# A change to a kernel

A Trainium2 kernel in raw Bass for eight cores. Each change is traced through the code before it is run; then its result is given, and at the end why.

## The inputs

From the reference program:

~~~python
kernel_name = 'mk_cond_resid_d4_seqx_r8_c6db6d'
~~~

The reference program's inputs, by name, type and shape, before any split over the cores:

~~~text
x: float32 [8, 128, 512]
itok_B_1_7: int32 [8]
itok_Bx16_0_63: int32 [8, 16]
itok_B_207_1644: int32 [8]
itok_B_0_2: int32 [8]
pos_BxS: int32 [8, 128]
itok_B_0_7: int32 [8]
mask_BxS_bf1: bool [8, 128]
L0_cond_weight: float32 [512, 512]
L0_cond_bias: float32 [512]
L0_cond_lora_a_weights: float32 [8, 16, 512]
L0_cond_lora_b_weights: float32 [8, 512, 16]
L0_cond_scaling_factors: float32 [8]
L1_cond_Wq: float32 [4096, 512]
L1_cond_Wk: float32 [1024, 512]
L1_cond_Wv: float32 [1024, 512]
L1_cond_Wo: float32 [512, 4096]
L1_cond_q_norm_w: float32 [128]
L1_cond_k_norm_w: float32 [128]
L1_cond_k_cache: float32 [64, 32, 8, 128]
L1_cond_v_cache: float32 [64, 32, 8, 128]
L2_cond_W: float32 [512, 512]
L2_cond_lora_A: float32 [5, 512, 32]
L2_cond_lora_B_w: float32 [512, 32]
L3_cond_wq: float32 [512, 4096]
L3_cond_wk: float32 [512, 1024]
L3_cond_wv: float32 [512, 1024]
L3_cond_wo: float32 [4096, 512]
L3_cond_aq: float32 [8, 512, 16]
L3_cond_bq: float32 [8, 16, 4096]
L3_cond_ak: float32 [8, 512, 16]
L3_cond_bk: float32 [8, 16, 1024]
L3_cond_av: float32 [8, 512, 16]
L3_cond_bv: float32 [8, 16, 1024]
L3_cond_ao: float32 [8, 4096, 16]
L3_cond_bo: float32 [8, 16, 512]
~~~

## The kernel

This version passes the check below. Parts that the changes do not touch are left out, as marked.

~~~python
from contextlib import ExitStack
import numpy as np
import concourse.bass as bass
from concourse import mybir
F32 = mybir.dt.float32
F32R = mybir.dt.float32r
I32 = mybir.dt.int32
U8 = mybir.dt.uint8
ALU = mybir.AluOpType
ACT = mybir.ActivationFunctionType
NCORES = 8
B, S, DM = 8, 128, 512
P = 128
CH = DM // P
HD = 128
HALF = HD // 2
G, HG = 8, 4
QW = HG * HD
KVW = 2 * HD
PW = QW + KVW
# ... lines 21 to 26 left out
GPG = 2
ADAPTERS0, ADAPTERS2, ADAPTERS3 = 8, 5, 8
RANK0, RANK2, RANK3 = 16, 32, 16
# ... lines 30 to 35 left out
EPS = 1e-6
MASKED1 = 1e30
FMAX = float(np.finfo(np.float32).max)
# ... lines 39 to 41 left out
PI_2 = round((TWO_PI - PI_1) * 2.0**21) / 2.0**21
PI_3 = TWO_PI - PI_1 - PI_2
SIN_MAX = 3.1415925
# ... lines 45 to 50 stand in the diff
    def __init__(self, hi, lo):
        self.hi, self.lo = hi, lo
    def __getitem__(self, key):
        return Pair(self.hi[key], self.lo[key])
class AttentionSems:
    def __init__(self, sem, layer):
        self.q_done = sem(layer + "_q_done")
        self.kv_done = sem(layer + "_kv_done")
        self.q_sb = sem(layer + "_q_sb")
        self.kv_sb = sem(layer + "_kv_sb")
        self.v_hi = sem(layer + "_v_hi")
        self.v_lo = sem(layer + "_v_lo")
        self.rope_a = sem(layer + "_rope_a")
        self.rope_b = sem(layer + "_rope_b")
        self.roped_done = sem(layer + "_roped_done")
# ... lines 66 to 76 left out
        self.o_sb = sem(layer + "_o_sb")
        self.out_done = sem(layer + "_out_done")
class CachedSems(AttentionSems):
# ... lines 80 to 85 stand in the diff
        self.vc_hi = sem(layer + "_vc_hi")
        self.vc_lo = sem(layer + "_vc_lo")
        self.summed = sem(layer + "_summed")
        self.scale_done = sem(layer + "_scale_done")
        self.scaled = sem(layer + "_scaled")
        self.pool_scaled = sem(layer + "_pool_scaled")
        self.x_added = sem(layer + "_x_added")
# ... lines 93 to 96 left out
class DenseSems:
    def __init__(self, sem, layer):
        self.a_in = sem(layer + "_a_in")
        self.a_hi = sem(layer + "_a_hi")
        self.a_split = sem(layer + "_a_split")
        self.b_in = sem(layer + "_b_in")
        self.low_done = sem(layer + "_low_done")
        self.low_sb = sem(layer + "_low_sb")
        self.sum_done = sem(layer + "_sum_done")
        self.x_added = sem(layer + "_x_added")
def build(nc, d, out):
    with ExitStack() as ctx:
        def sb(name, shape, dt=F32):
            return ctx.enter_context(nc.sbuf_tensor(name, shape, dt))
        def pair(name, shape):
            return Pair(sb(name + "_hi", shape, F32R), sb(name + "_lo", shape, F32R))
        def ps(name, width=512):
            return ctx.enter_context(nc.psum_tensor(name, [P, width], F32))
        def sem(name):
# ... lines 116 to 121 stand in the diff
        kv_st = sb("kv_st", [P, 2, CC, GPG * KVW])
        v = pair("v", [P, 2, NCH, HD])
        kT = pair("kT", [P, KEYS])
        qT = pair("qT", [P, QW])
        qT3 = sb("qT3", [P, QW])
        kT3 = sb("kT3", [P, HD])
        oT = sb("oT", [P, QW])
        probs = sb("probs", [P, HG, KEYS])
        pT = pair("pT", [P, 3, QW])
        qkv = sb("qkv", [P, PW])
        rope_a = sb("rope_a", [P, QW + HD])
        rope_b = sb("rope_b", [P, QW + HD])
        roped = sb("roped", [P, QW + HD])
        cos_q, sin_q, cos_k, sin_k, cos_3, sin_3 = (
            sb(n, [P, 1, HD]) for n in ("cos_q", "sin_q", "cos_k", "sin_k", "cos_3", "sin_3"))
# ... lines 137 to 142 left out
        fixed = sb("fixed", [P, 2 * N_ROWS + 1])
        rows = sb("rows", [P, N_ROWS], I32)
        pos = sb("pos", [P, 2])
        freqs = sb("freqs", [P, 2, HALF])
        ang = probs[:, 0, 0:2 * HALF]
        turns, part = (probs[:, 1, i * 4 * HALF:(i + 1) * 4 * HALF].rearrange("p (k e) -> p k e", k=2) for i in range(2))
        args = probs[:, 3, 0:4 * HALF].rearrange("p (k e) -> p k e", k=2)
        sines = sb("sines", [P, 2, 2, HALF])
        norm_w = sb("norm_w", [P, 4, HALF])
        norm_n = sb("norm_n", [P, 2, HALF])
        key_i = probs[:, 2, 0:CACHE].bitcast(I32)
        key_f = rope_b[:, 0:CACHE]
# ... lines 155 to 162 stand in the diff
        a3 = pair("a3", [P, CH, 2 * BLOCK])
        b_dense = sb("b_dense", [RANK2, DM + 1])
        lora_scale = b_dense[0:RANK0, DM:DM + 1]
        low = sb("low", [RANK2, S])
        low3_hi_q_kv = sb("low3_hi_q_kv", [2 * BLOCK, S], F32R)
        low3 = sb("low3", [STACK, 2, S], F32R)
# ... lines 169 to 174 left out
        warm = sb("warm", [P, 1])
        neg_half = sb("neg_half", [P, HG + 1])
        tp0, tp1, pq, po = ps("tp0"), ps("tp1"), ps("pq"), ps("po")
# ... lines 178 to 180 left out
        pkv = tp1[:, 0:KVW]
# ... lines 182 to 184 left out
        dense_ps = sc[0][:, 0:DM]
        low3_ps = tp0[0:2 * BLOCK, 0:S]
        flipped = [bank[:, 0:2 * S].rearrange("p (c s) -> p c s", c=2) for bank in (tp0, tp1)]
        small_in, fixed_in, x_in, const_in, attn_in = (sem(n) for n in (
            "small_in", "fixed_in", "x_in", "const_in", "attn_in"))
        bias_in, norms_in = sem("bias_in"), sem("norms_in")
        w_in_arrived = [sem(f"w_in_arrived{i}") for i in range(IN_SLOTS)]
        w_out_arrived = [[sem(f"w_out_arrived{i}_{h}") for h in range(HG)] for i in range(OUT_GROUPS)]
        w_in_hi, w_in_split = ([sem(f"{n}{c}") for c in range(CH)] for n in ("w_in_hi", "w_in_split"))
# ... lines 194 to 197 left out
        ident_made, rows_made, keys_made, half_made, dve_step = (sem(n) for n in (
            "ident_made", "rows_made", "keys_made", "half_made", "dve_step"))
        args_made, sines_made, cosines_made, tables_made, masks_made, mask3_made = (sem(n) for n in (
# ... lines 201 to 207 stand in the diff
        D0, A1, D2, A3 = DenseSems(sem, "d0"), CachedSems(sem, "a1"), DenseSems(sem, "d2"), AdaptedSems(sem, "a3")
        def out_arrived(m, h):
            return w_out_arrived[m % OUT_GROUPS][h], 16 * (m // OUT_GROUPS + 1)
        def in_width(n):
            return DM if n in (W0_AT, W2_AT) else PW
# ... lines 213 to 228 stand in the diff
            eng.wait_ge(w_in_arrived[slot], arrived)
            w = in_width(n)
# ... lines 231 to 237 stand in the diff
               .then_inc(w_in_split[c], 1)
        def wait_out_free(eng, m, h):
            used = m - OUT_GROUPS
            if used >= 0:
                A, g = (A1, used) if used < G else (A3, used - G)
                eng.wait_ge(A.out_done, HG * g + h + 1)
# ... lines 244 to 251 left out
        def kv_of(g, at, width):
            lo = (g % GPG) * KVW + at
            return kv_st[:, (g // GPG) % 2, :, lo:lo + width]
        def kv_arrived(g):
            return kv_in[(g // GPG) % 2], 16 * CC * (g // GPG // 2 + 1)
        block = ctx.enter_context(nc.Block())
        @block.sync
        def _(sp):
# ... lines 260 to 270 stand in the diff
                for h in range(HG):
                    wait_out_free(sp, m, h)
                    sp.dma_start(w_out[:, m % OUT_GROUPS, h, 0:DM], src[:, h]).then_inc(out_arrived(m, h)[0], 16)
            def place_b3(g):
                if g >= 2:
                    sp.wait_ge(A3.q_done, g - 1)
                    sp.wait_ge(A3.kv_done, g - 1)
                for i, part in enumerate((b3_lo, b3_hi, b3_hi)):
                    for below, lo, hi in ((0, 0, QW + HD), (RANK3, QW + HD, PW)):
# ... lines 280 to 301 stand in the diff
                    sp.wait_ge(b3_zeroed, 1)
                    place_b3(0)
                    place_b3(1)
                load_in(WQKV1_AT + g + 4)
                load_out(g + 1)
            load_in(WQKV3_AT + 3)
# ... lines 308 to 313 left out
            for half in range(2):
                at = slice(half * DM // 2, (half + 1) * DM // 2)
                sp.wait_ge(x_final, half + 1)
                sp.dma_start(out[:, at], x[:, at]).then_inc(out_stored, 16)
            sp.wait_ge(out_stored, 32)
        @block.tensor
        def _(pe):
# ... lines 321 to 324 left out
            def keep_warm(n):
                transposes([(po[:, 0:P], ident[:])] * n)
            def flip_x(added):
                for half in range(2):
                    if added is not None:
                        pe.wait_ge(added, half + 1)
                    transposes([(flipped[half][:, i], x[:, (2 * half + i) * P:(2 * half + i + 1) * P])
                                for i in range(2)]).then_inc(t_done, 1)
            def low_rank(bank, a, cols, last_of):
# ... lines 334 to 368 stand in the diff
                o_ps, kT_ps = (o_ps1, kT_ps1) if cached else (o_ps3, kT_ps3)
                def flip_cached(g):
                    pe.wait_ge(*kv_arrived(g))
                    k = kv_of(g, 0, HD)
# ... lines 373 to 379 stand in the diff
                            pe.wait_ge(low3_lo, 2)
                        pe.wait_ge(b3_placed[g % 2], B3_PLACED * (g // 2 + 1))
                        last = nc.tensor.matmul(pkv, low3[:, 1], b3[:, g % 2, QW:PW], start=False, stop=True)
                    last.then_inc(A.kv_done, 1)
# ... lines 384 to 392 stand in the diff
                            pe.wait_ge(low3_lo, 1)
                        pe.wait_ge(b3_placed[g % 2], B3_PLACED * (g // 2 + 1))
                        last = nc.tensor.matmul(pq[:], low3[:, 0], b3[:, g % 2, 0:QW], start=False, stop=True)
                    last.then_inc(A.q_done, 1)
                def low_ranks3():
                    pe.wait_ge(a3_split, 2)
                    for c in range(CH):
# ... lines 400 to 406 stand in the diff
                    pe.wait_ge(A.roped_done, 2 * g + 2)
                    if not cached:
                        pe.wait_ge(A.v_hi, g + 1)
                    transposes([(kT_ps, roped[:, QW:QW + HD])]).then_inc(A.qk_t, 1)
# ... lines 411 to 444 left out
                def times_v(g, c, chunks):
                    if c == 0:
                        if cached:
                            pe.wait_ge(A.q_sb, min(g + 2, G))
                            pe.wait_ge(A.vc_lo, g + 1)
                        pe.wait_ge(A.v_lo, g + 1)
                    pe.wait_ge(A.p_lo, chunks * g + c + 1)
                    three(o_ps, v[:, g % 2, c if cached else CC], pT[:, c % 3], c == 0, c == chunks - 1)\
# ... lines 453 to 458 stand in the diff
                    if not last:
                        project_kv(g + 1)
                    scores(g, [2, 3])
                    if not last:
                        project_q(g + 1)
# ... lines 464 to 472 left out
                    if not last:
                        pe.wait_ge(A.kv_sb, g + 2)
# ... lines 475 to 490 left out
                def step3(g):
# ... lines 492 to 509 left out
                            flip_k(g + 1)
                    if g > 0:
                        project_out(g - 1, [2, 3])
# ... lines 513 to 524 stand in the diff
                for g in range(G):
                    (step1 if cached else step3)(g)
                project_out(G - 1, range(HG))
            pe.wait_ge(ident_made, 2)
# ... lines 529 to 539 stand in the diff
                             is_transpose=True).then_inc(final_t, 1)
            pe.wait_ge(bo_in, 16)
            pe.wait_ge(final_sb, 1)
            for half in range(2):
                at = slice(half * DM // 2, (half + 1) * DM // 2)
                nc.tensor.matmul((tp1, pq)[half][:, 0:DM // 2], o_lowT, b_dense[0:RANK3, at], start=True, stop=True)\
                    .then_inc(final_sum, 1)
        @block.scalar
# ... lines 548 to 553 stand in the diff
                    copy(xT.hi[:, 2 * half:2 * half + 2], flipped[half]).then_inc(t_hi, 1)
            def low_of(D, rank, scale):
                act.wait_ge(D.low_done, 1)
                act.wait_ge(half_made, 1)
                copy(low[0:rank], tp1[0:rank, 0:S], scale=scale).then_inc(D.low_sb, 1)
            def take_kv(A, g):
                if g >= 1:
                    act.wait_ge(A.v_lo, g)
                act.wait_ge(A.kv_done, g + 1)
                copy(qkv[:, QW:PW], pkv).then_inc(A.kv_sb, 1)
                copy(v.hi[:, g % 2, CC, :], pkv[:, HD:KVW]).then_inc(A.v_hi, 1)
            def take_q(A, g):
                act.wait_ge(A.q_done, g + 1)
                copy(qkv[:, 0:QW], pq[:]).then_inc(A.q_sb, 1)
            def keys_hi(g):
                act.wait_ge(A1.kc_t, g + 1)
                copy(kT.hi[:, 0:CACHE], kcT_ps).then_inc(A1.kc_hi, 1)
            def values_hi(g):
                act.wait_ge(*kv_arrived(g))
                copy(v.hi[:, g % 2, 0:CC, :], kv_of(g, HD, HD)).then_inc(A1.vc_hi, 1)
# ... lines 574 to 579 left out
            def exp(A, g, h, width):
                act.wait_ge(A.masked, HG * g + h + 1)
                p = probs[:, h, 0:width]
                nc.scalar.activation(p, p, ACT.Exp, bias=neg_max[:, h:h + 1], scale=-1.0,
                                     accum_out=denom[:, h:h + 1]).then_inc(A.exp_done, 1)
# ... lines 585 to 592 left out
            def step1(g):
                last = g == G - 1
                between = g > 0 and not last
# ... lines 596 to 632 left out
                copy(oT[:], o_ps1).then_inc(A1.o_sb, 1)
# ... lines 634 to 636 left out
            def step3(g):
# ... lines 638 to 650 left out
                if 0 < g < G - 2:
                    in_hi(act, copy, WQKV3_AT + g + 2, 1)
                if not last:
                    take_flipped_q(A3, g + 1, qT3[:])
                    take_flipped_k(A3, g + 1, kT3[:], kT_ps3)
                if g + 3 < G:
                    in_hi(act, copy, WQKV3_AT + g + 3, 2)
# ... lines 658 to 687 stand in the diff
            for c in range(CH):
                in_hi(act, copy, WQKV3_AT, c)
            flip_hi(3)
            low_of(D2, RANK2, LORA_SCALING2)
            flip_hi(4)
# ... lines 693 to 712 left out
            copy(o_lowT, tp0[0:RANK3, 0:S]).then_inc(final_sb, 1)
        @block.vector
        def _(dve):
# ... lines 716 to 720 left out
                dve.wait_ge(dve_step, count[0])
            def lo_part(dst, src, hi_sem, value, lo_sem):
                dve.wait_ge(hi_sem, value)
# ... lines 724 to 730 stand in the diff
                lo_part(dst[:], st[:], D.a_hi, 1, D.a_split)
            def add_to_x(bank, added):
                for half in range(2):
                    at = slice(half * DM // 2, (half + 1) * DM // 2)
                    vec.tensor_tensor(x[:, at], x[:, at], bank[:, at], ALU.add).then_inc(added, 1)
            def add_sum(D):
                dve.wait_ge(D.sum_done, 1)
                add_to_x(dense_ps, D.x_added)
            def row_numbers():
                dve.wait_ge(small_in, 16)
                link(vec.tensor_copy(small_f[:], small[:]))
                dve.wait_ge(fixed_in, 16)
# ... lines 743 to 746 left out
            def turns_of_angles():
# ... lines 748 to 750 left out
                dve.wait_ge(const_in, 16)
# ... lines 752 to 759 left out
            def less_turns(i):
                link(vec.tensor_scalar(part, turns, (PI_1, PI_2, PI_3)[i], None, ALU.mult))
                both = ang.rearrange("p (o e) -> p o e", o=1).to_broadcast([P, 2, 2 * HALF])
                link(vec.tensor_tensor(args, both if i == 0 else args, part, ALU.subtract))
            def sine_arguments():
                link(vec.tensor_scalar(args[:, 1], args[:, 1], TWO_PI / 4, None, ALU.add))
                vec.tensor_scalar(args, args, SIN_MAX, -SIN_MAX, ALU.min, ALU.max).then_inc(args_made, 1)
# ... lines 767 to 774 left out
            def norm_weights():
                dve.wait_ge(norms_in, 16)
                link(vec.tensor_scalar(norm_w[:, 0:2], norm_w[:, 0:2], -SCALE, None, ALU.mult))
                vec.tensor_scalar(norm_n[:], norm_w[:].rearrange("p (t u) e -> p t u e", u=2)[:, :, 1, :],
                                  -1.0, None, ALU.mult).then_inc(norms_made, 1)
# ... lines 780 to 782 left out
            def cache_mask():
                vec.tensor_scalar(mask1[:, 0:CACHE], key_f, small_f[:, N_ROWS:N_ROWS + 1], MASKED1,
                                  ALU.is_ge, ALU.mult).then_inc(masks_made, 1)
            def token_mask():
                dve.wait_ge(attn_in, 16)
                vec.tensor_copy(mask3[:], attn_u8[:]).then_inc(mask3_made, 1)
# ... lines 789 to 796 left out
            def product(dst, src, at, table, lo, hi, n):
                view = lambda t, a: t[:, at:at + n * HD].rearrange("p (h e) -> p h e", e=HD)[:, :, a:a + hi - lo]
                return vec.tensor_tensor(view(dst, lo), view(qkv, src),
                                         table[:, :, lo:hi].to_broadcast([P, n, hi - lo]), ALU.mult)
            def norm_sums(g):
                dve.wait_ge(A1.q_sb, g + 1)
                for h in range(HG + 1):
                    if h == HG:
                        dve.wait_ge(A1.kv_sb, g + 1)
                    head = qkv[:, h * HD:(h + 1) * HD]
# ... lines 807 to 818 stand in the diff
                dve.wait_ge(A3.q_sb, g + 1)
                product(rope_a, 0, 0, cos_3, 0, HD, HG)
                product(rope_b, 0, 0, sin_3, HALF, HD, HG).then_inc(A3.rope_a, 1)
                dve.wait_ge(A3.rope_a, 2 * g + 1)
                dve.wait_ge(A3.rope_b, 2 * g + 1)
                vec.tensor_tensor(roped[:, 0:QW], rope_a[:, 0:QW], rope_b[:, 0:QW], ALU.add)\
                   .then_inc(A3.roped_done, 1)
                if between is not None:
                    between()
                dve.wait_ge(A3.kv_sb, g + 1)
                product(rope_a, 0, QW, cos_3, 0, HD, 1).then_inc(A3.rope_a, 1)
                dve.wait_ge(A3.rope_a, 2 * g + 2)
                dve.wait_ge(A3.rope_b, 2 * g + 2)
                vec.tensor_tensor(roped[:, QW:QW + HD], rope_a[:, QW:QW + HD], rope_b[:, QW:QW + HD], ALU.add)\
                   .then_inc(A3.roped_done, 1)
            def least1(g, h):
                dve.wait_ge(A1.score_done, HG * g + h + 1)
                halves = lambda t: t.rearrange("p (t k) -> p t k", t=2)
                vec.tensor_tensor_reduce(
                    out=halves(probs[:, h, :]), in0=halves(sc[h % 2][:])[:, :, 0:KH], in1=halves(mask1[:]),
                    scale=rstd[:, g % 2, h:h + 1], scalar=FMAX, op0=ALU.add, op1=ALU.min,
                    accum_out=neg_max[:, h:h + 1]).then_inc(A1.masked, 1)
            def step1(g):
                last = g == G - 1
                dve.wait_ge(A1.scale_done, g + 1)
# ... lines 844 to 875 left out
            def step3(g):
# ... lines 877 to 887 left out
                vec.tensor_tensor(p, p, recip[:].rearrange("p (h o) -> p h o", o=1).to_broadcast([P, HG, S]),
                                  ALU.mult).then_inc(A3.norm_done, 1)
# ... lines 890 to 893 left out
                if 0 < g < G - 2:
                    in_lo(dve, vec, WQKV3_AT + g + 2, 2)
                if g > 0:
                    p_lo(A3, g, 0, 1)
                if 0 < g < G - 2:
                    in_lo(dve, vec, WQKV3_AT + g + 2, 3)
# ... lines 900 to 936 stand in the diff
            for c in range(2, CH):
                in_lo(dve, vec, WQKV3_AT, c)
            dve.wait_ge(mask3_made, 2)
            vec.tensor_scalar(mask3[:], mask3[:], -1.0, FMAX, ALU.add, ALU.mult).then_inc(mask3_made, 1)
            add_sum(D2)
            flip_lo(4)
# ... lines 943 to 945 left out
            for m in range(2):
                at = slice(m * BLOCK, (m + 1) * BLOCK)
                vec.tensor_tensor(low3[2 * BLOCK:STACK, m], low3_ps[at], low3_hi_q_kv[at].bitcast(F32),
                                  ALU.subtract).then_inc(low3_lo, 1)
# ... lines 950 to 959 left out
            vec.tensor_copy(o_low[:], po2[:, DM - OH:OH]).then_inc(final_low, 1)
            vec.tensor_tensor(x[:, 0:OH], x[:, 0:OH], po[:, 0:OH], ALU.add)
            link(vec.tensor_tensor(x[:, OH:DM], x[:, OH:DM], po2[:, 0:DM - OH], ALU.add))
            for half in range(2):
                at = slice(half * DM // 2, (half + 1) * DM // 2)
                dve.wait_ge(final_sum, half + 1)
                vec.tensor_tensor(x[:, at], x[:, at], (tp1, pq)[half][:, 0:DM // 2], ALU.add).then_inc(x_final, 1)
        @block.gpsimd
        def _(pool):
            gp = nc.gpsimd
            def gather(dst, table, column, parts=P):
                return gp.indirect_dma_start(
                    dst, None, table, bass.IndirectOffsetOnAxis(rows[0:parts, column:column + 1], 0))
            def gather_kv(t, chunks=range(CC)):
                for c in chunks:
                    gather(kv_st[:, t % 2, c], d["kv"], ROW_KV + t * CC + c).then_inc(kv_in[t % 2], 16)
# ... lines 976 to 983 left out
            def tables3():
# ... lines 985 to 988 left out
                gp.tensor_copy(sin_3[:, 0, HALF:HD], sin3).then_inc(tables_made, 1)
            def split_values(g):
                pool.wait_ge(A1.vc_hi, g + 1)
                dst = v[:, g % 2, 0:CC, :]
                gp.tensor_tensor(dst.lo, kv_of(g, HD, HD), dst.hi.bitcast(F32), ALU.subtract).then_inc(A1.vc_lo, 1)
            def split_v(A, g):
                pool.wait_ge(A.v_hi, g + 1)
                dst = v[:, g % 2, CC, :]
                gp.tensor_tensor(dst.lo, qkv[:, QW + HD:PW], dst.hi.bitcast(F32), ALU.subtract).then_inc(A.v_lo, 1)
            def rope_part(at, n, sin, lo, hi):
                src = qkv[:, at:at + n * HD].rearrange("p (h e) -> p h e", e=HD)
# ... lines 1000 to 1005 stand in the diff
                    if n == 1:
                        pool.wait_ge(A1.kv_sb, g + 1)
                    rope_part(at, n, sin, 0, HALF)
                    rope_part(at, n, sin, HALF, HD).then_inc(A1.rope_b, 1)
                pool.wait_ge(A1.summed, (HG + 1) * (g + 1))
# ... lines 1011 to 1017 stand in the diff
                gp.tensor_tensor(roped[:, QW:QW + HD], roped[:, QW:QW + HD],
                                 rstd[:, g % 2, HG:HG + 1].to_broadcast([P, HD]), ALU.mult).then_inc(A1.roped_done, 1)
            def rope3(g):
                pool.wait_ge(A3.q_sb, g + 1)
                rope_part(0, HG, sin_3, 0, HALF).then_inc(A3.rope_b, 1)
                pool.wait_ge(A3.kv_sb, g + 1)
                rope_part(QW, 1, sin_3, 0, HALF)
                rope_part(QW, 1, sin_3, HALF, HD).then_inc(A3.rope_b, 1)
            def step1(g):
                last = g == G - 1
                if last:
                    pool.wait_ge(A1.recip_done, 2 * g + 1)
                    normalise(gp, 0, 2).then_inc(A1.pool_scaled, 1)
# ... lines 1031 to 1043 left out
                if g == G - 2:
                    pool.wait_ge(A1.kc_t, G)
                    pool.wait_ge(A1.vc_lo, G)
                    gather(b3_st, d["b3"], ROW_A3).then_inc(b3_in, 16)
# ... lines 1048 to 1050 left out
            def place_ao(g):
                used = g - OUT_GROUPS
# ... lines 1053 to 1066 left out
            def split_a3():
# ... lines 1068 to 1071 left out
                for to, at in places:
                    gp.tensor_copy(a3.hi[:, :, to], src[:, :, at]).then_inc(a3_hi, 1)
# ... lines 1074 to 1077 left out
            gp.memset(ident[:], 0.0).then_inc(ident_made, 1)
            pool.wait_ge(ident_made, 1)
            gp.affine_select(out=ident[:], in_=ident[:], compare_op=ALU.not_equal, fill=1.0, base=0,
                             pattern=[[-1, P]], channel_multiplier=1).then_inc(ident_made, 1)
            gp.memset(low[:], 1.0)
            gp.memset(neg_half[:], -0.5).then_inc(half_made, 1)
            gp.memset(mask1[:, CACHE:KEYS], 0.0).then_inc(masks_made, 1)
# ... lines 1085 to 1105 stand in the diff
                step1(g)
                if g == 4:
                    gather(a2_st[:], d["a2"], ROW_A2).then_inc(D2.a_in, 16)
                    gather(a3_st[:], d["a3"], ROW_A3).then_inc(a3_in, 16)
                if g == 5:
                    gather(ao_st[:].rearrange("p g w -> p (g w)"), d["ao3"], ROW_A3).then_inc(ao_in, 16)
                    tables3()
                    pool.wait_ge(mask3_made, 1)
                    gp.affine_select(out=mask3[:], in_=mask3[:], compare_op=ALU.is_ge, fill=0.0, base=0,
                                     pattern=[[-1, S]], channel_multiplier=1).then_inc(mask3_made, 1)
# ... lines 1116 to 1122 left out
            pool.wait_ge(D2.sum_done, 1)
            gather(b_dense[0:RANK3, 0:DM], d["bo3"], ROW_BO3, RANK3).then_inc(bo_in, 16)
# ... lines 1125 to 1133 left out
def kernel(**inputs):
# ... lines 1135 to 1147 left out
    half = np.arange(HALF, dtype=np.float32)
    freqs = np.stack([
# ... lines 1150 to 1152 left out
    fixed = np.zeros((P, 2 * N_ROWS + 1), np.float32)
# ... lines 1154 to 1211 left out
~~~

## The check

Each version is built for the chip and then run in the instruction-level simulator with its race detector on. The run must end, and the outputs must be finite and agree with the reference within bounds. A version can fail by a data race, a semaphore race, a deadlock, NaN or inf, wrong values, a read of memory that it has not written, or a refusal by the build. The simulator fills memory that was never written with NaN and refuses most reads of bytes that still belong to an earlier tile.

## Change 1, to the kernel above

~~~diff
--- before.py
+++ after.py
@@ -45,6 +45,7 @@
 ROUND = 1.5 * 2.0**23
 W0_AT, WQKV1_AT, W2_AT, WQKV3_AT = 0, 1, 1 + G, 2 + G
 IN_SLOTS, OUT_GROUPS = 8, 3
+FIRST_SPLIT = WQKV1_AT + 2
 ROW_A0, ROW_B0, ROW_A2, ROW_A3, ROW_BO3, ROW_KV = range(6)
 N_ROWS = ROW_KV + CC * G // GPG
 class Pair:
@@ -80,6 +81,8 @@
     def __init__(self, sem, layer):
         super().__init__(sem, layer)
         self.qk_lo = sem(layer + "_qk_lo")
+        self.k_added = sem(layer + "_k_added")
+        self.k_scale_done = sem(layer + "_k_scale_done")
         self.kc_t = sem(layer + "_kc_t")
         self.kc_hi = sem(layer + "_kc_hi")
         self.kc_lo = sem(layer + "_kc_lo")
@@ -116,6 +119,7 @@
             return ctx.enter_context(nc.semaphore(name))
         x = sb("x", [P, DM])
         xT = pair("xT", [P, CH, S])
+        xT_f = sb("xT_f", [P, CH, S])
         w_in_st = sb("w_in_st", [P, IN_SLOTS, PW])
         w_in = pair("w_in", [P, 2, CH, PW])
         w_out = sb("w_out", [P, OUT_GROUPS, HG, OW])
@@ -155,8 +159,7 @@
         sumsq = sb("sumsq", [P, HG + 1])
         rstd = sb("rstd", [P, 2, HG + 1])
         neg_max, denom, recip = (sb(n, [P, HG]) for n in ("neg_max", "denom", "recip"))
-        a0_st = sb("a0_st", [P, CH * RANK0])
-        a0 = pair("a0", [P, CH * RANK0])
+        a0 = sb("a0", [P, CH * RANK0])
         a2_st = sb("a2_st", [P, CH * RANK2])
         a2 = pair("a2", [P, CH * RANK2])
         a3_st = sb("a3_st", [P, CH * 3 * RANK3])
@@ -201,7 +204,8 @@
             "args_made", "sines_made", "cosines_made", "tables_made", "masks_made", "mask3_made"))
         norms_made, a3_zeroed, a3_hi, a3_split = (sem(n) for n in (
             "norms_made", "a3_zeroed", "a3_hi", "a3_split"))
-        t_done, t_hi, t_lo = sem("t_done"), sem("t_hi"), sem("t_lo")
+        t_done, t_f, t_hi, t_lo = sem("t_done"), sem("t_f"), sem("t_hi"), sem("t_lo")
+        x1_hi, x1_lo = sem("x1_hi"), sem("x1_lo")
         low3_done, low3_hi, low3_lo = sem("low3_done"), sem("low3_hi"), sem("low3_lo")
         final_low, final_t, final_sb, final_sum, x_final, out_stored = (sem(n) for n in (
             "final_low", "final_t", "final_sb", "final_sum", "x_final", "out_stored"))
@@ -213,16 +217,18 @@
         def in_slot(n, c):
             k = n * CH + c
             return k % IN_SLOTS, 16 * (k // IN_SLOTS + 1)
-        def wait_in_free(eng, n):
-            used = n - 2
-            if used < 0:
-                return
-            if used in (W0_AT, W2_AT):
-                eng.wait_ge((D0 if used == W0_AT else D2).sum_done, 1)
+        def wait_multiplied(eng, n):
+            if n in (W0_AT, W2_AT):
+                eng.wait_ge((D0 if n == W0_AT else D2).sum_done, 1)
             else:
-                A, g = (A1, used - WQKV1_AT) if used < W2_AT else (A3, used - WQKV3_AT)
+                A, g = (A1, n - WQKV1_AT) if n < W2_AT else (A3, n - WQKV3_AT)
                 eng.wait_ge(A.q_done, g + 1)
                 eng.wait_ge(A.kv_done, g + 1)
+        def split_count(n):
+            return n - FIRST_SPLIT + 1
+        def wait_in_free(eng, n):
+            if n - 2 >= FIRST_SPLIT:
+                wait_multiplied(eng, n - 2)
         def in_hi(eng, copy, n, c):
             slot, arrived = in_slot(n, c)
             wait_in_free(eng, n)
@@ -231,7 +237,7 @@
             copy(w_in.hi[:, n % 2, c, 0:w], w_in_st[:, slot, 0:w]).then_inc(w_in_hi[c], 1)
         def in_lo(eng, ops, n, c):
             slot, _ = in_slot(n, c)
-            eng.wait_ge(w_in_hi[c], n + 1)
+            eng.wait_ge(w_in_hi[c], split_count(n))
             w = in_width(n)
             ops.tensor_tensor(w_in.lo[:, n % 2, c, 0:w], w_in_st[:, slot, 0:w],
                               w_in.hi[:, n % 2, c, 0:w].bitcast(F32), ALU.subtract)\
@@ -260,11 +266,13 @@
             def load_in(n):
                 src = (d["w0"] if n == W0_AT else d["w2"] if n == W2_AT else
                        d["wqkv1"][n - WQKV1_AT] if n < W2_AT else d["wqkv3"][n - WQKV3_AT])
+                used = n - IN_SLOTS // CH
+                if 0 <= used < FIRST_SPLIT:
+                    wait_multiplied(sp, used)
                 for c in range(CH):
                     slot, _ = in_slot(n, c)
-                    k = n * CH + c - IN_SLOTS
-                    if k >= 0:
-                        sp.wait_ge(w_in_split[k % CH], k // CH + 1)
+                    if used >= FIRST_SPLIT:
+                        sp.wait_ge(w_in_split[c], split_count(used))
                     sp.dma_start(w_in_st[:, slot, 0:in_width(n)], src[:, c]).then_inc(w_in_arrived[slot], 16)
             def load_out(m):
                 src = d["wo1"][m] if m < G else d["wo3"][m - G]
@@ -280,22 +288,18 @@
                         at = i * BLOCK + below
                         sp.dma_start(b3[at:at + RANK3, g % 2, lo:hi].bitcast(F32),
                                      part[g * RANK3:(g + 1) * RANK3, lo:hi]).then_inc(b3_placed[g % 2], 16)
+            sp.dma_start(fixed[:], d["fixed"]).then_inc(fixed_in, 16)
             sp.dma_start(small[:], d["small"]).then_inc(small_in, 16)
-            sp.dma_start(fixed[:], d["fixed"]).then_inc(fixed_in, 16)
-            sp.dma_start(freqs[:], d["freqs"].to_broadcast([P, 2, HALF])).then_inc(const_in, 16)
-            sp.dma_start(x[:], d["x"]).then_inc(x_in, 16)
             load_in(W0_AT)
             sp.dma_start(b_dense[RANK0:RANK0 + 1, 0:DM], d["bias"]).then_inc(bias_in, 16)
             sp.dma_start(norm_w[:], d["norms"].to_broadcast([P, 4, HALF])).then_inc(norms_in, 16)
             load_in(WQKV1_AT)
+            load_in(WQKV1_AT + 1)
+            sp.dma_start(b_dense[0:RANK2, 0:DM], d["b2"]).then_inc(D2.b_in, 16)
             sp.dma_start(attn_u8[:], d["attn"].to_broadcast([P, S])).then_inc(attn_in, 16)
-            load_in(WQKV1_AT + 1)
-            sp.wait_ge(*kv_arrived(0))
+            load_out(0)
             load_in(WQKV1_AT + 2)
-            load_out(0)
             load_in(WQKV1_AT + 3)
-            sp.wait_ge(D0.sum_done, 1)
-            sp.dma_start(b_dense[0:RANK2, 0:DM], d["b2"]).then_inc(D2.b_in, 16)
             for g in range(G):
                 if g == G - 1:
                     sp.wait_ge(b3_split, 1)
@@ -334,35 +338,60 @@
                 for c in range(CH):
                     last = three(bank, a[:, cols(c)], xT[:, c], c == 0, c == CH - 1)
                 last.then_inc(last_of, 1)
+            def weigh_whole(bank, n, lo, hi, stop, flips=None, between=None):
+                for c in range(CH):
+                    slot, arrived = in_slot(n, c)
+                    if flips is not None:
+                        pe.wait_ge(t_f, 2 * flips - 1 + c // 2)
+                    pe.wait_ge(w_in_arrived[slot], arrived)
+                    last = nc.tensor.matmul(bank, xT_f[:, c], w_in_st[:, slot, lo:hi], start=(c == 0),
+                                            stop=stop and c == CH - 1)
+                    if c == CH - 2 and between is not None:
+                        between()
+                return last
             def weigh(bank, n, lo, hi, stop, flips=None, between=None):
                 for c in range(CH):
                     if flips is not None:
-                        pe.wait_ge(t_hi, 2 * flips - 1 + c // 2)
-                    pe.wait_ge(w_in_split[c], n + 1)
+                        pe.wait_ge(t_hi, 2 * (flips - 2) - 1 + c // 2)
+                    pe.wait_ge(w_in_split[c], split_count(n))
                     w = w_in[:, n % 2, c, lo:hi]
                     nc.tensor.matmul(bank, xT.hi[:, c], w.hi, start=(c == 0), stop=False)
                     nc.tensor.matmul(bank, xT.hi[:, c], w.lo, start=False, stop=False)
                 if flips is not None:
-                    pe.wait_ge(t_lo, 2 * flips)
+                    pe.wait_ge(t_lo, 2 * (flips - 2))
                 if between is not None:
                     between()
                 for c in range(CH):
                     last = nc.tensor.matmul(bank, xT.lo[:, c], w_in.hi[:, n % 2, c, lo:hi],
                                             start=False, stop=stop and c == CH - 1)
                 return last
-            def dense(D, n, a, rank, flips, rows_b):
+            def dense0():
                 def low_ranks():
-                    pe.wait_ge(D.a_split, 1)
-                    low_rank(tp1[0:rank, 0:S], a, lambda c: slice(c * rank, (c + 1) * rank), D.low_done)
-                weigh(dense_ps, n, 0, DM, False, flips, low_ranks)
-                pe.wait_ge(D.b_in, 16)
-                if rows_b > rank:
-                    pe.wait_ge(bias_in, 16)
-                    pe.wait_ge(half_made, 1)
-                pe.wait_ge(D.low_sb, 1)
-                nc.tensor.matmul(dense_ps, low[0:rows_b], b_dense[0:rows_b, 0:DM], start=False, stop=True)\
-                    .then_inc(D.sum_done, 1)
-                flip_x(D.x_added)
+                    pe.wait_ge(D0.a_in, 16)
+                    for c in range(CH):
+                        last = nc.tensor.matmul(tp1[0:RANK0, 0:S], a0[:, c * RANK0:(c + 1) * RANK0], xT_f[:, c],
+                                                start=(c == 0), stop=(c == CH - 1))
+                    last.then_inc(D0.low_done, 1)
+                weigh_whole(dense_ps, W0_AT, 0, DM, False, 1, low_ranks)
+                pe.wait_ge(D0.b_in, 16)
+                pe.wait_ge(bias_in, 16)
+                pe.wait_ge(half_made, 1)
+                pe.wait_ge(D0.low_sb, 1)
+                nc.tensor.matmul(dense_ps, low[0:RANK0 + 1], b_dense[0:RANK0 + 1, 0:DM], start=False, stop=True)\
+                    .then_inc(D0.sum_done, 1)
+                keep_warm(4)
+                flip_x(D0.x_added)
+                keep_warm(5)
+            def dense2():
+                def low_ranks():
+                    pe.wait_ge(D2.a_split, 1)
+                    low_rank(tp1[0:RANK2, 0:S], a2, lambda c: slice(c * RANK2, (c + 1) * RANK2), D2.low_done)
+                weigh(dense_ps, W2_AT, 0, DM, False, 3, low_ranks)
+                pe.wait_ge(D2.b_in, 16)
+                pe.wait_ge(D2.low_sb, 1)
+                nc.tensor.matmul(dense_ps, low[0:RANK2], b_dense[0:RANK2, 0:DM], start=False, stop=True)\
+                    .then_inc(D2.sum_done, 1)
+                flip_x(D2.x_added)
                 keep_warm(5)
             def attention(A, cached):
                 first_in, first_out = (WQKV1_AT, 0) if cached else (WQKV3_AT, G)
@@ -373,7 +402,13 @@
                     transposes([(kcT_ps[:, c * P:(c + 1) * P], k[:, c]) for c in range(CC)])\
                         .then_inc(A.kc_t, 1)
                 def project_kv(g):
-                    last = weigh(pkv, first_in + g, QW, PW, cached)
+                    n = first_in + g
+                    if n < FIRST_SPLIT:
+                        if g == 0:
+                            pe.wait_ge(t_f, 4)
+                        last = weigh_whole(pkv, n, QW, PW, True)
+                    else:
+                        last = weigh(pkv, n, QW, PW, cached)
                     if not cached:
                         if g == 0:
                             pe.wait_ge(low3_hi, 5)
@@ -384,9 +419,12 @@
                 def project_q(g):
                     if cached and g >= 2:
                         pe.wait_ge(A.o_sb, g - 1)
-                    flips = None if g > 0 else 2 if cached else 4
-                    last = weigh(pq[:], first_in + g, 0, QW, cached, flips,
-                                 low_ranks3 if g == 0 and not cached else None)
+                    n = first_in + g
+                    if n < FIRST_SPLIT:
+                        last = weigh_whole(pq[:], n, 0, QW, True)
+                    else:
+                        last = weigh(pq[:], n, 0, QW, cached, 4 if n == WQKV3_AT else None,
+                                     low_ranks3 if n == WQKV3_AT else None)
                     if not cached:
                         if g == 0:
                             pe.wait_ge(low3_hi, 3)
@@ -400,7 +438,7 @@
                         last = three(low3_ps, a3[:, c], xT[:, c], c == 0, c == CH - 1)
                     last.then_inc(low3_done, 1)
                 def flip_q(g):
-                    pe.wait_ge(A.roped_done, 2 * g + 1)
+                    pe.wait_ge(A.roped_done, 2 if cached and g == 0 else 2 * g + 1)
                     transposes([(qT_ps[:, h * P:(h + 1) * P], roped[:, h * HD:(h + 1) * HD])
                                 for h in range(HG)]).then_inc(A.qk_t, 1)
                 def flip_k(g):
@@ -453,6 +491,9 @@
                         .then_inc(A.pv_done, 1)
                 def step1(g):
                     last = g == G - 1
+                    if g == 1:
+                        pe.wait_ge(x1_hi, 1)
+                        pe.wait_ge(x1_lo, 1)
                     pe.wait_ge(A.qk_lo, 2 * g + 2)
                     pe.wait_ge(A.kc_lo, g + 1)
                     scores(g, [0, 1])
@@ -513,12 +554,15 @@
                     times_v(g, 0, 1)
                     if g == 0:
                         flip_k(g + 1)
-                project_q(0)
-                project_kv(0)
                 if cached:
-                    keep_warm(8)
+                    project_kv(0)
                     flip_cached(0)
-                keep_warm(6)
+                    project_q(0)
+                    keep_warm(16)
+                else:
+                    project_q(0)
+                    project_kv(0)
+                    keep_warm(6)
                 flip_q(0)
                 flip_k(0)
                 keep_warm(12)
@@ -529,11 +573,11 @@
             keep_warm(14)
             pe.wait_ge(x_in, 16)
             flip_x(None)
-            keep_warm(4)
-            dense(D0, W0_AT, a0, RANK0, 1, RANK0 + 1)
+            keep_warm(12)
+            dense0()
             attention(A1, True)
             flip_x(A1.x_added)
-            dense(D2, W2_AT, a2, RANK2, 3, RANK2)
+            dense2()
             attention(A3, False)
             pe.wait_ge(final_low, 1)
             nc.tensor.matmul(tp0[0:RANK3, 0:S], o_low[:], ident[:], start=True, stop=True,
@@ -548,6 +592,10 @@
         def _(act):
             def copy(o, i, **kw):
                 return nc.scalar.activation(o, i, ACT.Copy, **kw)
+            def flip_whole(n):
+                for half in range(2):
+                    act.wait_ge(t_done, 2 * n - 1 + half)
+                    copy(xT_f[:, 2 * half:2 * half + 2], flipped[half]).then_inc(t_f, 1)
             def flip_hi(n):
                 for half in range(2):
                     act.wait_ge(t_done, 2 * n - 1 + half)
@@ -658,30 +706,24 @@
                     in_hi(act, copy, WQKV3_AT + g + 3, 3)
                 act.wait_ge(A3.pv_done, g + 1)
                 copy(oT[:], o_ps3).then_inc(A3.o_sb, 1)
-            flip_hi(1)
-            for c in range(2, CH):
-                in_hi(act, copy, W0_AT, c)
-            for c in range(CH):
-                if c == 2:
-                    act.wait_ge(D0.b_in, 16)
-                    low_of(D0, RANK0, lora_scale)
-                if c < 2:
-                    act.wait_ge(w_in_split[c], 1)
-                in_hi(act, copy, WQKV1_AT, c)
-            flip_hi(2)
+            act.dma_start(x[:], d["x"]).then_inc(x_in, 16)
+            act.dma_start(freqs[:], d["freqs"].to_broadcast([P, 2, HALF])).then_inc(const_in, 16)
+            flip_whole(1)
             act.wait_ge(args_made, 1)
             nc.scalar.activation(sines[:].rearrange("p k l e -> p k (l e)"), args, ACT.Sin).then_inc(sines_made, 1)
-            in_hi(act, copy, WQKV1_AT + 1, 0)
+            act.wait_ge(half_made, 1)
+            nc.scalar.activation(warm[:], neg_half[:, 0:1], ACT.Exp)
+            act.wait_ge(D0.b_in, 16)
+            low_of(D0, RANK0, lora_scale)
+            flip_whole(2)
+            take_kv(A1, 0)
+            keys_hi(0)
+            act.wait_ge(t_f, 4)
+            copy(xT.hi[:], xT_f[:]).then_inc(x1_hi, 1)
+            values_hi(0)
             take_q(A1, 0)
-            in_hi(act, copy, WQKV1_AT + 1, 2)
-            take_kv(A1, 0)
-            nc.scalar.activation(warm[:], neg_half[:, 0:1], ACT.Exp)
-            keys_hi(0)
-            in_hi(act, copy, WQKV1_AT + 1, 3)
             take_flipped_q(A1, 0, qT.hi[:])
             take_flipped_k(A1, 0, kT.hi[:, CACHE:KEYS], kT_ps1)
-            in_hi(act, copy, WQKV1_AT + 1, 1)
-            values_hi(0)
             in_hi(act, copy, WQKV1_AT + 2, 2)
             for g in range(G):
                 step1(g)
@@ -724,7 +766,7 @@
                 vec.tensor_tensor(dst.lo, src, dst.hi.bitcast(F32), ALU.subtract).then_inc(lo_sem, 1)
             def flip_lo(n):
                 for half in range(2):
-                    lo_part(xT[:, 2 * half:2 * half + 2], flipped[half], t_hi, 2 * n - 1 + half, t_lo)
+                    lo_part(xT[:, 2 * half:2 * half + 2], flipped[half], t_hi, 2 * (n - 2) - 1 + half, t_lo)
             def split_a(D, st, dst):
                 dve.wait_ge(D.a_in, 16)
                 vec.tensor_copy(dst.hi[:], st[:]).then_inc(D.a_hi, 1)
@@ -807,12 +849,34 @@
                     vec.tensor_tensor_reduce(
                         out=rope_a[:, h * HD:(h + 1) * HD], in0=head, in1=head, scale=1.0 / HD, scalar=EPS,
                         op0=ALU.mult, op1=ALU.add, accum_out=sumsq[:, h:h + 1]).then_inc(A1.summed, 1)
+            def norm_sum0(h, scratch):
+                head = qkv[:, h * HD:(h + 1) * HD]
+                vec.tensor_tensor_reduce(
+                    out=scratch, in0=head, in1=head, scale=1.0 / HD, scalar=EPS,
+                    op0=ALU.mult, op1=ALU.add, accum_out=sumsq[:, h:h + 1]).then_inc(A1.summed, 1)
+            def rope_k0():
+                dve.wait_ge(A1.kv_sb, 1)
+                norm_sum0(HG, qT3[:, 0:HD])
+                product(rope_a, 0, QW, cos_k, 0, HD, 1).then_inc(A1.rope_a, 1)
+                dve.wait_ge(A1.rope_a, 1)
+                dve.wait_ge(A1.rope_b, 1)
+                vec.tensor_tensor(roped[:, QW:QW + HD], rope_a[:, QW:QW + HD], rope_b[:, QW:QW + HD], ALU.add)\
+                   .then_inc(A1.k_added, 1)
+            def rope_q0():
+                dve.wait_ge(A1.q_sb, 1)
+                product(rope_a, 0, 0, cos_q, 0, HD, HG)
+                product(rope_b, 0, 0, sin_q, HALF, HD, HG).then_inc(A1.rope_a, 1)
+                dve.wait_ge(A1.rope_a, 2)
+                dve.wait_ge(A1.rope_b, 2)
+                vec.tensor_tensor(roped[:, 0:QW], rope_a[:, 0:QW], rope_b[:, 0:QW], ALU.add).then_inc(A1.roped_done, 1)
+                for h in range(HG):
+                    norm_sum0(h, oT[:, h * HD:(h + 1) * HD])
             def rope1(g):
                 dve.wait_ge(A1.summed, (HG + 1) * (g + 1))
                 product(rope_a, 0, 0, cos_q, 0, HD, HG)
                 product(rope_a, 0, QW, cos_k, 0, HD, 1).then_inc(A1.rope_a, 1)
             def rope_sum1(g):
-                dve.wait_ge(A1.rope_a, g + 1)
+                dve.wait_ge(A1.rope_a, g + 2)
                 dve.wait_ge(A1.rope_b, 2 * g + 2)
                 vec.tensor_tensor(roped[:], rope_a[:], rope_b[:], ALU.add).then_inc(A1.roped_done, 1)
             def rope3(g, between=None):
@@ -900,37 +964,25 @@
             row_numbers()
             turns_of_angles()
             key_numbers()
-            for c in range(2):
-                in_hi(dve, vec.tensor_copy, W0_AT, c)
-                in_lo(dve, vec, W0_AT, c)
-            for c in range(2, CH):
-                in_lo(dve, vec, W0_AT, c)
-            flip_lo(1)
-            split_a(D0, a0_st, a0)
-            less_turns(0)
-            in_lo(dve, vec, WQKV1_AT, 0)
-            less_turns(1)
+            for i in range(3):
+                less_turns(i)
+            sine_arguments()
             cache_mask()
-            add_sum(D0)
-            less_turns(2)
-            sine_arguments()
-            in_lo(dve, vec, WQKV1_AT, 3)
-            flip_lo(2)
             norm_weights()
             tables()
             dve.wait_ge(cosines_made, 1)
-            token_mask()
-            norm_sums(0)
-            rope1(0)
-            rope_sum1(0)
-            in_lo(dve, vec, WQKV1_AT + 1, 2)
+            add_sum(D0)
+            rope_k0()
             keys_lo(0)
+            rope_q0()
             q_lo(0)
             k_lo(0)
-            in_lo(dve, vec, WQKV1_AT + 1, 3)
+            dve.wait_ge(x1_hi, 1)
+            vec.tensor_tensor(xT.lo[:], xT_f[:], xT.hi[:].bitcast(F32), ALU.subtract).then_inc(x1_lo, 1)
             for g in range(G):
                 step1(g)
             split_a(D2, a2_st, a2)
+            token_mask()
             dve.wait_ge(A1.out_done, HG * G)
             add_to_x(po[:], A1.x_added)
             flip_lo(3)
@@ -1000,6 +1052,21 @@
                 dst = rope_b[:, at:at + n * HD].rearrange("p (h e) -> p h e", e=HD)
                 return gp.tensor_tensor(dst[:, :, lo:hi], src[:, :, HALF - lo:HALF - lo + HALF],
                                         sin[:, :, lo:hi].to_broadcast([P, n, HALF]), ALU.mult)
+            def rope0():
+                pool.wait_ge(A1.kv_sb, 1)
+                rope_part(QW, 1, sin_k, 0, HALF)
+                rope_part(QW, 1, sin_k, HALF, HD).then_inc(A1.rope_b, 1)
+                pool.wait_ge(A1.summed, 1)
+                gp.tensor_tensor(rstd[:, 0, HG:HG + 1], sumsq[:, HG:HG + 1], neg_half[:, 0:1], ALU.pow)\
+                  .then_inc(A1.k_scale_done, 1)
+                pool.wait_ge(A1.k_scale_done, 1)
+                pool.wait_ge(A1.k_added, 1)
+                gp.tensor_tensor(roped[:, QW:QW + HD], roped[:, QW:QW + HD],
+                                 rstd[:, 0, HG:HG + 1].to_broadcast([P, HD]), ALU.mult).then_inc(A1.roped_done, 1)
+                pool.wait_ge(A1.q_sb, 1)
+                rope_part(0, HG, sin_q, 0, HALF).then_inc(A1.rope_b, 1)
+                pool.wait_ge(A1.summed, HG + 1)
+                gp.tensor_tensor(rstd[:, 0, 0:HG], sumsq[:, 0:HG], neg_half[:, 0:HG], ALU.pow).then_inc(A1.scale_done, 1)
             def rope1(g):
                 pool.wait_ge(A1.q_sb, g + 1)
                 for at, n, sin in ((0, HG, sin_q), (QW, 1, sin_k)):
@@ -1011,7 +1078,7 @@
                 gp.tensor_tensor(rstd[:, g % 2, :], sumsq[:], neg_half[:], ALU.pow).then_inc(A1.scale_done, 1)
                 if g > 1:
                     pool.wait_ge(A1.rope_b, 2 * g + 2)
-                    pool.wait_ge(A1.rope_a, g + 1)
+                    pool.wait_ge(A1.rope_a, g + 2)
                     gp.tensor_tensor(roped[:], rope_a[:], rope_b[:], ALU.add).then_inc(A1.roped_done, 1)
                 pool.wait_ge(A1.scale_done, g + 1)
                 pool.wait_ge(A1.roped_done, 2 * g + 1)
@@ -1085,21 +1152,17 @@
             pool.wait_ge(half_made, 1)
             gp.iota(key_i, pattern=[[1, CACHE]], base=0, channel_multiplier=0).then_inc(keys_made, 1)
             pool.wait_ge(rows_made, 1)
-            gather(a0_st[:], d["a0"], ROW_A0).then_inc(D0.a_in, 16)
+            gather(a0[:], d["a0"], ROW_A0).then_inc(D0.a_in, 16)
             gather(b_dense[0:RANK0], d["b0"], ROW_B0, RANK0).then_inc(D0.b_in, 16)
             gather_kv(0)
-            for c in range(1, 3):
-                in_lo(pool, gp, WQKV1_AT, c)
             for t in (a3.hi, a3.lo):
                 gp.memset(t[:].bitcast(F32), 0.0).then_inc(a3_zeroed, 1)
             gp.memset(b3[:].bitcast(F32), 0.0).then_inc(b3_zeroed, 1)
             sines1()
             pool.wait_ge(tables_made, 1)
             pool.wait_ge(masks_made, 2)
-            rope1(0)
+            rope0()
             split_v(A1, 0)
-            for c in range(2):
-                in_lo(pool, gp, WQKV1_AT + 1, c)
             split_values(0)
             gather_kv(1)
             for g in range(G):
~~~

### Trace

1. The diff, in order.
 - Constants and semaphores: `FIRST_SPLIT` = 3, `k_added`, `k_scale_done`, `t_f`, `x1_hi`, `x1_lo`.
 - SBUF: `xT_f` is new (2 KiB per partition). `a0_st` and the `a0` pair become one fp32 `a0`.
 - `wait_multiplied` is new; `split_count`, `wait_in_free` and `in_lo` count splits from n=3.
 - sp: `load_in` waits, and the order of the first loads. `x` and `freqs` move to the ACT queue.
 - PE: `weigh_whole`, `dense0`, `dense2`, `project_kv`, `project_q`, the `flip_q` wait, the waits in `step1(1)`, the prologue order.
 - ACT: `flip_whole`, a new prologue, the `x1_hi` copy.
 - DVE: `flip_lo` counts, `norm_sum0`, `rope_k0`, `rope_q0`, the `rope_sum1` wait, a new prologue, and `token_mask()` moved below the `step1` loop.
 - Pool: `rope0`, a `rope_a` wait of g+2, `in_lo` calls removed, direct gather into `a0`.

2. Do the staging slots stay safe without splits? n=0 fills slots 0-3 and n=1 slots 4-7. n=2 has used=0 and waits `D0.sum_done` 1. n=3 has used=1 and waits `q_done` 1 and `kv_done` 1. n=4 waits for 2 of each. n=5 has used=3 and waits `w_in_split[c]` at `split_count(3)` = 1. PE reads n=0, 1 and 2 directly with `weigh_whole`, so each reload follows its last reader.

3. Is the first `w_in` use free? n=3 takes half 1 and n=4 half 0. Neither half was written before, so `wait_in_free` may skip both. n=5 waits `wait_multiplied(3)`, which is `q_done` 3 and `kv_done` 3. The first `w_in_hi[c]` increment is n=3's, and `split_count(3)` is 1, so these counts agree.

4. Is `b_dense` overwritten early by `b2`? The sp queue has just issued `load_in(WQKV1_AT + 1)`, which waits `D0.sum_done` 1. The matmul that reads `b_dense` makes that increment. `lora_scale` is column DM, outside the `b2` write, and ACT reads it before `low_sb`. Closed.

5. Flip counts. `flip_whole(1)` waits `t_done` 1 and 2 and gives `t_f` 1 and 2. `flip_whole(2)` waits 3 and 4 and gives 3 and 4. `flip_hi(3)` waits `t_done` 5 and 6 and gives `t_hi` 1 and 2. For flips=3, `weigh` waits `2 * (flips - 2) - 1 + c // 2`, which is 1 and 2. For flips=4 it waits 3 and 4, with `t_lo` 4. `low_ranks` in `dense0` writes tp1 at c=2, after `t_f` 2, so ACT has left flipped[1]. `project_kv(0)` writes tp1 after `t_f` 4.

6. Who writes `xT` for n=3? ACT copies `xT_f` into `xT.hi` (`x1_hi`) and DVE writes `xT.lo` (`x1_lo`). PE first reads them in `step1(1)` through `project_kv(2)`, after waiting on both. `step1(0)` projects n=2 from `xT_f`. Closed.

7. First rope. `rope_a` gets 1 from `rope_k0` and 2 from `rope_q0`, then g=1 brings 3. `rope_sum1(1)` waits g+2 = 3. Pool gives `rope_b` 1 for k and 2 for q. DVE writes `rope_b` columns HALF:HD of each q head and Pool 0:HALF, disjoint. `roped_done` rises once from Pool and once from DVE, and PE's `flip_q(0)` and `flip_k(0)` both wait for 2. The DVE read of `sin_q` follows `rope_b` 1, which Pool raises after `sines1()` and its `tables_made` wait; the body of `sines1` is left out.

8. Scratch in `norm_sum0`: `qT3[:, 0:HD]` and `oT`. Pool waits `summed` 5, then raises `scale_done` 1, on which DVE `step1(0)` waits. ACT writes `oT` only after that step's `pv_done`. `sumsq` columns 0:HG are ready at `summed` 5, and the HG column at 1. Closed.

9. Can the new prologue stall? Pool needs `kv_sb` 1, which needs `kv_done` 1, `t_f` 4 and `D0.x_added`. None of these needs `rope0`. ACT's `values_hi(0)` needs `kv_arrived(0)`, gathered by Pool before its `a3` and `b3` memsets. PE's `flip_q(0)` needs `q_sb` 1, and ACT reaches `take_q` after `keys_hi(0)`, which PE's `flip_cached(0)` feeds before `project_q(0)`. It moves.

10. Does moving `token_mask()` leave its consumer fed? It is the producer of the first increment: `vec.tensor_copy(mask3[:], attn_u8[:]).then_inc(mask3_made, 1)`. DVE now issues it after `for g in range(G): step1(g)` and after `split_a(D2, a2_st, a2)`. The Pool consumer is inside its own loop: after `step1(g)`, under `if g == 5:`, stands `pool.wait_ge(mask3_made, 1)`, followed by the `affine_select` that makes the second increment. The remaining increment, DVE's `tensor_scalar` of `mask3`, stands behind `dve.wait_ge(mask3_made, 2)`. So only `token_mask` can lift the count from 0.

11. Can DVE finish `step1(7)` while Pool stands at g=5? DVE `step1` opens with `dve.wait_ge(A1.scale_done, g + 1)`, so g=7 needs 8. Pool supplies these: `rope0` gives 1, and each `rope1(g)` gives one more after its own `summed` and `q_sb` waits. The call inside Pool `step1` is left out. With g=0 made before the loop, the loop supplies g=1 to 7. At one per step, Pool steps 0 to 5 make `scale_done` 7.

12. Could an earlier call make the eighth? The printed waits limit it. `rope1(7)` writes `rstd[:, 1, :]`, which DVE's `least1(5, h)` reads. Even with `scale_done` 8 early, the printed last branch of Pool `step1(7)` holds `normalise(gp, 0, 2).then_inc(A1.pool_scaled, 1)`, and Pool cannot reach it. That half of the last softmax, and then `out_done` 64, would lack it. Where PE waits `pool_scaled` is left out, but the ordinary reading stops at `scale_done` 8.

13. The cycle: Pool, after `step1(5)`, waits `mask3_made` 1. DVE must pass `step1(7)` to raise it. DVE `step1(7)` waits `scale_done` 8, which Pool makes in `step1(6)`. No other engine increments `mask3_made`. The gather behind `split_a` (`D2.a_in`) was issued at g=4 and is not part of the cycle.

14. Weighing. The slot counts, flip counts, first rope and scratch buffers close. The moved mask conversion forms a wait cycle between DVE and Pool that timing cannot avoid. No earlier race was found in the printed lines. The forecast is a hang late in layer 1.

Verdict before the run: it deadlocks (chance of passing: 4 in 100).

### Result

The version deadlocked.

~~~text
DeadlockException: Deadlock detected!
simulate(): machine quiescent with 55 timeline(s) still parked — deadlock:
  core 0 I-1386: parked on SemWait { wait: SyncWait { sync_type: semaphore, id: 192, ant_name: Some("a1_roped_done"), wait_mode: sem_ge_imm, wait_value: Some(15), wait_reg: None }, receive_overhead_ns: 29 }
  core 0 I-176: parked on SemWait { wait: SyncWait { sync_type: semaphore, id: 131, ant_name: Some("w_in_split0"), wait_mode: sem_ge_imm, wait_value: Some(7), wait_reg: None }, receive_overhead_ns: 0 }
  core 0 I-2582: parked on SemWait { wait: SyncWait { sync_type: semaphore, id: 193, ant_name: Some("a1_qk_t"), wait_mode: sem_ge_imm, wai
~~~

## Trying a fix

Steps 10 to 13 found this fault. The cut message parks a wait on `a1_roped_done` 15, layer 1's g=7 count, which Pool's halted loop never feeds; `w_in_split0` 7 is `load_in(11)` waiting on n=9. `token_mask()` must precede DVE's `step1` loop.

~~~diff
--- before.py
+++ after.py
@@ -980,8 +980,8 @@
             dve.wait_ge(x1_hi, 1)
             vec.tensor_tensor(xT.lo[:], xT_f[:], xT.hi[:].bitcast(F32), ALU.subtract).then_inc(x1_lo, 1)
+            token_mask()
             for g in range(G):
                 step1(g)
             split_a(D2, a2_st, a2)
-            token_mask()
             dve.wait_ge(A1.out_done, HG * G)
             add_to_x(po[:], A1.x_added)
~~~

`mask3_made` 1 now rises before DVE enters `step1(0)`, so Pool passes its g=5 wait. `attn_in` needs only sp past `load_in(WQKV1_AT + 1)`, hence `D0.sum_done`, which PE makes without the later DVE work. No count or buffer changes, and `mask3` was already written this early in the passing kernel. The remaining risk is a second fault after g=7, in the renumbered `t_hi` or `w_in_split` counts, which the hang could have hidden. Chance of passing: 87 in 100.

The patched version passed the check.

The run confirms that the wait cycle is gone and that no second fault hid behind it in the simulator; the patched version was not run on a chip. The patch cures the fault. It gives up the late place of the mask conversion, so DVE waits for `attn_in` before `step1(0)`. A call inside DVE's loop, after `step1(4)`, looks possible too: by the printed opening wait, that step needs `scale_done` 5. So the try's sentence that `token_mask()` must precede DVE's `step1` loop is stricter than the fault requires: the call must only stand before DVE's first need of Pool work issued after the g=5 wait.

## Why change 1 failed

A wait must not stand, in one engine's in-order stream, before work that the wait's sole producer needs first. The rule comes from the code: each engine runs its stream in order, and `mask3_made` has one source for its first count. The old kernel was protected by `token_mask()` standing before `norm_sums(0)`. A chip would hang too (not run); the Trainium skill's "Debugging Trainium Hangs" lists unsatisfiable semaphore waits as a cause.

The trace in hindsight. The forecast of the trace was right, and by the right cause. Steps 10, 11 and 13 decided it.

Step 12 is false where it says "`out_done` 64": `HG * G` is 4 × 8 = 32. The conclusion does not depend on it.

Steps 11 to 13 rested on the left-out body of Pool `step1`, with one `rope1` call per step as a guess. The parked wait of layer 1's last head group fits that reading, and the run of the patched version bears out the cycle. The printed part of the message does not show the wait on `mask3_made` itself. Step 7 left the body of `sines1` open; no race was reported there or elsewhere in the prologue. That settles these points for the simulator only.

To carry over. When a producer call is moved past a loop, find the first wait on its semaphore on every other engine, including waits under an `if g == ...` inside that engine's loop, and check whether the loop that the call was moved past needs anything issued after that wait.
